# A change to a kernel

A Trainium2 kernel in Tile. Each change is traced through the code before it is run; then its result is given, and at the end why.

## The kernel

This version passes the check below. Lines that stand in the diff are not repeated here, as marked.

~~~python
from contextlib import ExitStack
import concourse.bass as bass
import concourse.tile as tile
from concourse import mybir
from concourse.masks import make_identity
from concourse._compat import with_exitstack
F32 = mybir.dt.float32
FR = mybir.dt.float32r
AF = mybir.ActivationFunctionType
ALU = mybir.AluOpType
ET = mybir.EngineType
AX = mybir.AxisListType
PSUM = bass.MemoryType.PSUM
X_A11, X_A12, X_A22, X_S1, X_S2, X_S3, X_S4 = range(7)
W_B11, W_B22, W_B21, W_T1, W_T2, W_T3, W_T4 = range(7)
PROD = {
    1: (X_A11, W_B11),
    2: (X_A12, W_B21),
    3: (X_S4, W_B22),
    4: (X_A22, W_T4),
    5: (X_S1, W_T1),
    6: (X_S2, W_T2),
    7: (X_S3, W_T3),
}
@with_exitstack
def kernel_body(
    ctx: ExitStack,
    tc: tile.TileContext,
    x: bass.AP,
    cx: bass.AP,
    Wq: bass.AP,
    bq: bass.AP,
    Wk: bass.AP,
    bk: bass.AP,
    Wv: bass.AP,
    bv: bass.AP,
    w_router: bass.AP,
    w_gating: bass.AP,
    w_gate: bass.AP,
    w_up: bass.AP,
    w_down: bass.AP,
    out: bass.AP,
):
    nc = tc.nc
    P = 128
    B, TQ, D = x.shape
    TK = cx.shape[1]
    E, _, FF = w_gate.shape
    KC = D // P
    NJ = FF // (2 * P)
    NT = B * TQ
    KT = 125
    NK = TK // KT
    G = 4
    GT = G * TQ
    NH = 2
    HT = NT // NH
    HB = B // NH
    N = HT // 2
    NTT = HT // P
    SCALE = 1.0 / 16.0
    EPS = 1e-5
# ... lines 63 to 78 stand in the diff
        n = 1
        for s in shape[1:]:
            n *= s
        v = t[: shape[0], :n]
# ... lines 83 to 89 stand in the diff
    make_identity(nc, ident)
    nhalf = cpool.tile([P, G], F32, name="nhalf")
# ... lines 92 to 129 stand in the diff
        nc.scalar.dma_start(wn[:, 0], Wq.rearrange("(c p) d -> p c d", p=P))
        nc.sync.dma_start(wn[:, 1], Wk.rearrange("(c p) d -> p c d", p=P))
        row(b_b[:, 0], bq)
# ... lines 133 to 144 stand in the diff
        for s in range(2):
            for j in range(KC):
                ps = psa([P, D], f"ps_w{s}{j}")
                for i in range(KC):
                    nc.tensor.transpose(
                        ps[:, i * P : (i + 1) * P], wn[:, s, i, j * P : (j + 1) * P], ident
                    )
                nc.scalar.copy(wT[:, s, j, :], ps)
    def join_weights():
        for i in range(KC):
            ps = psa([P, D], f"ps_m{i}")
            for j in range(KC):
                nc.tensor.matmul(
                    ps, wT[:, 0, j, i * P : (i + 1) * P], wT[:, 1, j, :],
                    start=(j == 0), stop=(j == KC - 1),
# ... lines 160 to 166 stand in the diff
                op0=ALU.mult, op1=ALU.add, accum_out=r_sb[:, i : i + 1],
            )
        nc.vector.tensor_tensor_reduce(
            out=junk, in0=b_b[:, 1], in1=b_b[:, 0], scale=1.0, scalar=0.0,
            op0=ALU.mult, op1=ALU.add, accum_out=bqk_b,
        )
    def join_key_bias():
        ps = psa([P, D], "ps_vb")
        for j in range(KC):
            nc.tensor.matmul(
                ps, bkb[:, j, :], wT[:, 0, j, :], start=(j == 0), stop=(j == KC - 1)
            )
        nc.vector.tensor_copy(v_b, ps)
    qkT = {}
    cs = {}
    def attn_group(g):
        xt = xg[g]
        st = spool.tile([TQ, G, nc.vector.BN_STATS_DIM], F32, tag="st4", name=f"sta{g}", bufs=2)
        mv = spool.tile([TQ, G, nc.vector.BN_AGGR_DIM], F32, tag="mv4", name=f"mva{g}", bufs=2)
# ... lines 186 to 219 stand in the diff
                    ps, m_sb[:, k, m * P : (m + 1) * P], xnT[:, k, :],
                    start=(k == 0), stop=(k == KC - 1),
                )
# ... lines 223 to 286 stand in the diff
                nc.tensor.matmul(
# ... lines 288 to 306 stand in the diff
        t0 = b * TQ
        while t0 < (b + 1) * TQ:
            tt, p0 = divmod(t0, P)
            n = min(P - p0, (b + 1) * TQ - t0)
            nc.sync.dma_start(acc[tt][p0 : p0 + n, :], x1[t0 - b * TQ : t0 - b * TQ + n, :])
            t0 += n
        st = spool.tile([TQ, nc.vector.BN_STATS_DIM], F32, tag="st1", name=f"stb{b}")
        mv = spool.tile([TQ, nc.vector.BN_AGGR_DIM], F32, tag="mv1", name=f"mvb{b}")
        nc.vector.bn_stats(st, x1)
        nc.vector.bn_aggr(mv, st)
# ... lines 317 to 375 stand in the diff
        nc.vector.reduce_sum(ps_, pr, axis=AX.X)
        nc.vector.tensor_scalar_add(ps_, ps_, 1e-9)
        nc.vector.reciprocal(ps_, ps_)
# ... lines 379 to 445 stand in the diff
        opening = t // 2 not in bk_
        if opening:
            gather(t // 2)
            bk_[t // 2] = psum(f"D{t // 2}", f"pd{h}_{e}_{t // 2}")
# ... lines 450 to 456 stand in the diff
            done.setdefault(t // 2, []).append((h, e, t, pd))
    def gather(bank, aside=False):
        if len(done.get(bank, ())) < min(2, NTT - 2 * bank):
            return
        for h, e, t, pd in done.pop(bank):
# ... lines 462 to 468 stand in the diff
                nc.vector.scalar_tensor_tensor(
                    acc[tt], pd, w, acc[tt], op0=ALU.mult, op1=ALU.add
                )
        if e == E - 1:
            t0 = (h * NTT + 2 * bank) * P
            a = accs[h, bank]
            nc.sync.dma_start(
# ... lines 476 to 485 stand in the diff
    def unwritten(d):
        n, _, _, fi, t = d[:5]
        halves = ((0,), (0, 1), (1,))[(t > 2) + (t > 3)]
        return n == newest[0] and any(f"hlo{T}{1 - fi}" in carry for T in halves)
    newest = [None]
    owed = [0]
    def fill(k, old_only=False):
        owed[0] += k
        while owed[0] and len(downs) > KEEP and not unwritten(downs[0]) and not (
            old_only and downs[0][0] == newest[0]
        ):
            down_group()
            owed[0] -= 1
# ... lines 499 to 508 stand in the diff
    def finish(*names):
        for name in names:
            if name in carry:
                carry.pop(name)()
    def parts(hid, blk):
        T, F = blk
        return [t[:, T * N : (T + 1) * N] for t in hid[F]]
    def keep_hidden(hid, blk):
        hi, lo = parts(hid, blk)
        s = sg[blk]
        nc.scalar.copy(hi, s)
        carry["hlo%d%d" % blk] = lambda: nc.vector.tensor_sub(lo, s, f(hi))
    def put_off(hid, blk, src):
        s = sg[blk]
        hi, lo = parts(hid, blk)
        carry["hf%d%d" % blk] = lambda: nc.vector.tensor_mul(s, s, src)
# ... lines 525 to 628 stand in the diff
        else:
            carry["silu01"] = lambda: silu(n, (0, 1), c12)
        if up:
            T_OF = (range(0, 3), range(4, NTT), range(3, 4))
            order = [(0, t) for t in T_OF[0]]
            order += [(1, t) for t in T_OF[1]]
            order += [(0, t) for t in T_OF[1]] + [(0, 3)]
            order += [(1, t) for t in T_OF[0]] + [(1, 3)]
            if n == len(steps) - 1:
                order.append(order.pop(order.index((0, NTT - 1))))
            seen = set()
# ... lines 640 to 679 stand in the diff
    nc.vector.tensor_copy(bkb, bk_c.unsqueeze(2).to_broadcast([P, KC, P]))
    join_biases()
    turn_weights()
    join_weights()
    go(groups[0], 2)
    batch(0, 2)
    go(groups[0], 2)
    join_key_bias()
    nc.scalar.copy(wv_hi, wv)
    nc.gpsimd.tensor_sub(wv_lo, wv, f(wv_hi))
    batch(1, 2)
    go(groups[0], 2)
    groups[1] = attn_group(1)
    go(groups[1], 3)
    batch(2, 2)
    batch(0)
# ... lines 696 to 805 stand in the diff
    "L0_ffn_w_down",
]
_OUTS = [((16, 112, 256), "float32")]
def kernel(**inputs):
    import numpy as _np
    import concourse.bacc as _bacc
    import concourse.tile as _tile
    from concourse import mybir as _mybir
    from concourse.bass_utils import run_bass_kernel_spmd as _run
    nc = _bacc.Bacc("TRN2", target_bir_lowering=False, num_devices=1)
    arrays, args = {}, []
    for name in _INS:
        a = _np.ascontiguousarray(inputs[name])
        arrays[f"in_{name}_dram"] = a
        args.append(
            nc.dram_tensor(
                f"in_{name}_dram", a.shape, _mybir.dt.from_np(a.dtype), kind="ExternalInput"
            ).ap()
        )
    for i, (shape, dtype) in enumerate(_OUTS):
        dt = _mybir.dt.from_np(_np.dtype(dtype))
        args.append(nc.dram_tensor(f"out_{i}_dram", shape, dt, kind="ExternalOutput").ap())
    with _tile.TileContext(nc) as tc:
        kernel_body(tc, *args)
    r = _run(nc, [arrays], core_ids=[0])
    got = tuple(r.results[0][f"out_{i}_dram"] for i in range(len(_OUTS)))
    return got[0]
~~~

## The check

Each version is built for the chip and then run in the instruction-level simulator with its race detector on. The run must end, and the outputs must be finite and agree with the reference within bounds. A version can fail by a data race, a semaphore race, a deadlock, NaN or inf, wrong values, a read of memory that it has not written, or a refusal by the build. The simulator fills memory that was never written with NaN and refuses most reads of bytes that still belong to an earlier tile. Tile gives a tile its slot at its first write; tiles of one tag take their slots in the order in which the code first writes them, while other ready work may be reordered; a deadlock over slots is found when the kernel is built.

## Change 1, to the kernel above

~~~diff
--- before.py
+++ after.py
@@ -63,16 +63,16 @@
     out_f = out.rearrange("b t d -> (b t) d")
     cpool = ctx.enter_context(tc.tile_pool(name="const", bufs=1))
     fpool = ctx.enter_context(tc.tile_pool(name="ffn", bufs=2))
-    apool = ctx.enter_context(tc.tile_pool(name="attn", bufs=2))
     spool = ctx.enter_context(tc.tile_pool(name="small", bufs=3))
     pspool = ctx.enter_context(tc.tile_pool(name="ps", bufs=1, space=PSUM))
+    ctx.enter_context(tc.manual_schedule(engines={ET.PE, ET.DVE, ET.Activation, ET.Pool}))
+    V, GP = nc.vector, nc.gpsimd
     PASSES = ((0, 0), (0, 1), (1, 0))
     def f(t):
         return t.bitcast(F32)
     def psum(tag, name):
         return pspool.tile([P, 512], F32, tag=tag, name=name)
-    TAGS_ALL = ["a", "A", "B", "C", "D0", "D1", "D2", "D3"]
-    tags = {"list": TAGS_ALL, "n": 0}
+    tags = {"list": ["A", "B", "C", "E", "D0", "D1", "D2", "D3"], "n": 0}
     def psa(shape, name):
         t = psum(tags["list"][tags["n"] % len(tags["list"])], name)
         tags["n"] += 1
@@ -83,7 +83,10 @@
         if len(shape) == 3:
             v = v.rearrange("p (a b) -> p a b", a=shape[1])
         return v
-    zero = fpool.tile([P, 256], F32, tag="y", name="zero", bufs=3)
+    BUFS = {"w": 8, "d": 4, "hhi": 4, "hlo": 4, "s": 11, "v1": 2, "raw": 3, "rawd": 2, "tt": 2, "y": 3}
+    def buf(tag, shape, name, dtype=F32):
+        return fpool.tile(shape, dtype, tag=tag, name=name, bufs=BUFS[tag])
+    zero = buf("y", [P, 256], "zero")
     nc.vector.memset(zero, 0.0)
     zero = zero.bitcast(mybir.dt.bfloat16)
     ident = cpool.tile([P, P], F32, name="ident")
@@ -92,38 +95,52 @@
     nc.vector.memset(nhalf, -0.5)
     warm = cpool.tile([P, G], F32, name="warm")
     nc.scalar.activation(warm, nhalf, AF.Exp)
-    xs_hi = [cpool.tile([P, N], FR, name=f"xs_hi{i}") for i in range(7)]
-    xs_lo = [cpool.tile([P, N], FR, name=f"xs_lo{i}") for i in range(7)]
-    x1T = cpool.tile([P, KC, HT], F32, name="x1T")
+    xs_hi = [[cpool.tile([P, N], FR, name=f"xs_hi{h}{i}") for i in range(7)] for h in range(NH)]
+    xs_lo = [[cpool.tile([P, N], FR, name=f"xs_lo{h}{i}") for i in range(7)] for h in range(NH)]
     pairs = [(h, b, min(2, NTT - 2 * b)) for h in range(NH) for b in range((NTT + 1) // 2)]
     accs = {(h, b): cpool.tile([P, n, D], F32, name=f"acc{h}{b}") for h, b, n in pairs}
     acc = [accs[h, b][:, i, :] for h, b, n in pairs for i in range(n)]
     cw = cpool.tile([P, NT // P, E], F32, name="cw")
-    wv_hi = cpool.tile([P, KC, D], FR, name="wv_hi")
-    wv_lo = cpool.tile([P, KC, D], FR, name="wv_lo")
-    m_sb = cpool.tile([P, KC, D], F32, name="m_sb")
     r_sb = cpool.tile([P, KC], F32, name="r_sb")
-    bv_b = cpool.tile([P, D], F32, name="bv_b")
-    v_b = cpool.tile([P, D], F32, name="v_b")
     bqk_b = cpool.tile([P, 1], F32, name="bqk_b")
     wr = cpool.tile([P, KC, 2 * E], F32, name="wr")
+    WF = 2 * 7 * P
+    wide = [buf("w", [P, WF], f"wide{i}") for i in range(7)]
+    qk_b = [wide[0][:, i * KC * GT : (i + 1) * KC * GT] for i in range(2)]
+    late = [wide[i] for i in (3, 1, 2)]
+    xg_b = [t[:TQ, : G * D] for t in late]
+    ctx_b = [t[:KT, G * D : G * D + NK * D] for t in late]
+    xnT_b = wide[4][:, : KC * GT]
+    x1_b = [wide[4][:TQ, KC * GT + i * D : KC * GT + (i + 1) * D] for i in range(3)]
+    x1T = [wide[5 + h].rearrange("p (k t) -> p k t", k=KC) for h in range(NH)]
+    wn = buf("d", [P, 2, KC, D], "wn")
+    wT = buf("d", [P, 2, KC, D], "wT")
+    wv_b = buf("d", [P, 2, KC, D], "wv_b", FR)
+    wv_hi, wv_lo = wv_b[:, 0], wv_b[:, 1]
+    mix = buf("d", [P, 4, D], "mix")
+    m_sb, bv_b, v_b = mix[:, :KC], mix[:, KC], mix[:, KC + 1]
+    b_b = buf("rawd", [P, 2, D], "b_b")
+    wv = buf("rawd", [P, KC, D], "wv")
+    bk_c = spool.tile([P, KC], F32, tag="bk_c", name="bk_c", bufs=1)
+    junk = cpool.tile([P, D], F32, name="junk")
+    bkb = buf("y", [P, D], "bkb").rearrange("p (k q) -> p k q", k=KC)
     xg = {}
     ctxs = {}
     def load_x(g):
-        t = apool.tile([TQ, G, D], F32, tag="xg", name=f"xg{g}", bufs=3)
+        t = xg_b[g % 3].rearrange("t (b d) -> t b d", b=G)
         nc.sync.dma_start(t, x[g * G : (g + 1) * G].rearrange("b t d -> t b d"))
         xg[g] = t
-    def load_ctx(b, pool=apool, tag="ctx", bufs=2):
-        t = pool.tile([KT, NK, D], F32, tag=tag, name=f"ctx{b}", bufs=bufs)
-        nc.sync.dma_start(t, cx[b].rearrange("(c p) d -> p c d", p=KT))
+    CB = 11
+    def load_ctx(b):
+        i = b % CB
+        if i < 8:
+            t = buf(("hhi", "hlo")[i % 2], [KT, NK, D], f"ctx{b}")
+        else:
+            t = ctx_b[i - 8].rearrange("p (c d) -> p c d", c=NK)
+        src = cx[b].rearrange("(p c) d -> p c d", c=NK)
+        nc.sync.dma_start(t[:TQ], src[:TQ])
+        nc.sync.dma_start(t[TQ:], src[TQ:])
         ctxs[b] = t
-    wn = fpool.tile([P, 2, KC, D], F32, tag="hhi", name="wn", bufs=4)
-    wT = fpool.tile([P, 2, KC, D], F32, tag="hlo", name="wT", bufs=4)
-    bk_c = spool.tile([P, KC], F32, tag="bk_c", name="bk_c", bufs=1)
-    b_b = fpool.tile([P, 2, D], F32, tag="dhi", name="b_b", bufs=2)
-    bkb = fpool.tile([P, D], F32, tag="y", name="bkb", bufs=3)
-    bkb = bkb.rearrange("p (k q) -> p k q", k=KC)
-    wv = fpool.tile([P, KC, D], F32, tag="rawd", name="wv", bufs=2)
     def load_weights():
         def row(t, v):
             nc.sync.dma_start(t, v.rearrange("(o d) -> o d", o=1).to_broadcast([P, D]))
@@ -133,12 +150,12 @@
         with nc.allow_non_contiguous_dma(reason="bias columns"):
             nc.sync.dma_start(bk_c, bk.rearrange("(c p) -> p c", p=P))
         row(b_b[:, 1], bk)
-        ctx_early(0)
-        ctx_early(1)
+        load_ctx(0)
+        load_ctx(1)
         row(bv_b, bv)
-        ctx_early(2)
+        load_ctx(2)
         nc.sync.dma_start(wv, Wv.rearrange("(c p) d -> p c d", p=P))
-        ctx_early(3)
+        load_ctx(3)
         nc.sync.dma_start(wr[:, :, :E], w_router.rearrange("(c p) e -> p c e", p=P))
         nc.sync.dma_start(wr[:, :, E:], w_gating.rearrange("(c p) e -> p c e", p=P))
     def turn_weights():
@@ -160,7 +177,6 @@
                 )
             nc.scalar.copy(m_sb[:, i, :], ps)
     def join_biases():
-        junk = apool.tile([P, D], F32, tag="junk", name="junkb", bufs=1)
         for i in range(KC):
             nc.vector.tensor_tensor_reduce(
                 out=junk, in0=wn[:, 1, i, :], in1=b_b[:, 0], scale=1.0, scalar=0.0,
@@ -186,34 +202,34 @@
         rs = spool.tile([TQ, G], F32, tag="rs4", name=f"rsa{g}", bufs=2)
         for i in range(G):
             if i % 2 == 0:
-                yield "rest", 1
+                yield
             nc.vector.bn_stats(st[:, i, :], xt[:, i, :])
             nc.vector.bn_aggr(mv[:, i, :], st[:, i, :])
         nc.vector.tensor_scalar_add(rs, mv[:, :, 1], EPS)
         nc.gpsimd.tensor_tensor(rs, rs, nhalf[:TQ, :G], op=ALU.pow)
-        xn = apool.tile([TQ, G, D], F32, tag="xn", name=f"xn{g}", bufs=1)
+        xn2 = [buf("tt", [TQ, 2, D], f"xn{g}_{i}") for i in range(2)]
+        xn = [xn2[i // 2][:, i % 2, :] for i in range(G)]
         for i in range(G):
             if i % 2 == 0:
-                yield "rest", 1
+                yield
             nc.vector.tensor_scalar(
-                xn[:, i, :], xt[:, i, :], mv[:, i, 0:1], rs[:, i : i + 1],
+                xn[i], xt[:, i, :], mv[:, i, 0:1], rs[:, i : i + 1],
                 op0=ALU.subtract, op1=ALU.mult,
             )
             nc.gpsimd.tensor_add(xt[:, i, :], xt[:, i, :], bv_b[:TQ])
-        xnT = apool.tile([P, KC, GT], F32, tag="xnT", name=f"xnT{g}", bufs=1)
+        xnT = xnT_b.rearrange("p (k t) -> p k t", k=KC)
         c = spool.tile([TQ, G], F32, tag="c", name=f"c{g}", bufs=2)
-        junk = apool.tile([TQ, D], F32, tag="junk", name=f"junk{g}", bufs=1)
         for k in range(KC):
-            yield "end", None
+            yield
             ps = psa([P, GT], f"ps_xT{g}_{k}")
             for i in range(G):
                 nc.tensor.transpose(
-                    ps[:, i * TQ : (i + 1) * TQ], xn[:, i, k * P : (k + 1) * P], ident[:TQ, :TQ]
+                    ps[:, i * TQ : (i + 1) * TQ], xn[i][:, k * P : (k + 1) * P], ident[:TQ, :TQ]
                 )
             nc.scalar.copy(xnT[:, k, :], ps)
-        qk = apool.tile([P, KC, GT], F32, tag="qkT", name=f"qkT{g}")
+        qk = qk_b[g % 2].rearrange("p (k t) -> p k t", k=KC)
         for m in range(KC):
-            yield "end", None
+            yield
             ps = psa([P, GT], f"ps_qk{g}_{m}")
             for k in range(KC):
                 nc.tensor.matmul(
@@ -223,64 +239,50 @@
             nc.scalar.activation(qk[:, m, :], ps, AF.Identity, bias=r_sb[:, m : m + 1])
             for i in range(2 * m, 2 * m + 2):
                 nc.vector.tensor_tensor_reduce(
-                    out=junk, in0=xn[:, i, :], in1=v_b[:TQ], scale=1.0, scalar=0.0,
+                    out=junk[:TQ], in0=xn[i], in1=v_b[:TQ], scale=1.0, scalar=0.0,
                     op0=ALU.mult, op1=ALU.add, accum_out=c[:, i : i + 1],
                 )
         nc.vector.tensor_scalar(c, c, bqk_b[:TQ], None, op0=ALU.add)
         cs[g] = c
         qkT[g] = qk
-    def attn_batch(b, spread):
+    def attn_batch(b):
         g, i = divmod(b, G)
         ct = ctxs[b]
-        if spread:
-            t = apool.tile([P, KC, TK], F32, tag="ctT", name=f"ctT{b}", bufs=1)
-            ctT = [t[:, k, :] for k in range(KC)]
-        else:
-            ctT = [tmp("s", f"ctT{b}_{k}", 11)[:, :TK] for k in range(KC)]
+        ctT = [buf("s", [P, TK], f"ctT{b}_{k}") for k in range(KC)]
         for k in range(KC):
-            yield (("end", 1), ("mid", 0))[k]
             ps = psa([P, TK], f"ps_cT{b}_{k}")
             for c in range(NK):
                 nc.tensor.transpose(
                     ps[:, c * KT : (c + 1) * KT], ct[:, c, k * P : (k + 1) * P], ident[:KT, :KT]
                 )
             nc.scalar.copy(ctT[k], ps)
-        yield "end", 0
-        while g not in qkT:
-            yield "end", 0
+            yield
         sc = psa([TQ, TK], f"ps_s{b}")
         for k in range(KC):
             nc.tensor.matmul(
                 sc, qkT[g][:, k, i * TQ : (i + 1) * TQ], ctT[k],
                 start=(k == 0), stop=(k == KC - 1),
             )
-        if spread:
-            yield "head", 1
         mx = spool.tile([TQ, 1], F32, tag="mx", name=f"mx{b}")
         nc.vector.reduce_max(mx, sc, axis=AX.X)
         cb = cs[g][:, i : i + 1]
         nc.vector.tensor_scalar(mx, mx, cb, None, op0=ALU.add)
         nb = spool.tile([TQ, 1], F32, tag="nb", name=f"nb{b}")
         nc.vector.tensor_scalar(nb, cb, mx, SCALE, op0=ALU.subtract, op1=ALU.mult)
-        yield "act", 1
-        p = apool.tile([TQ, TK], F32, tag="p", name=f"p{b}")
+        yield
+        p = buf("s", [TQ, TK], f"p{b}")
         l = spool.tile([TQ, 1], F32, tag="l", name=f"l{b}")
         nc.scalar.activation(p, sc, AF.Exp, bias=nb, scale=SCALE, accum_out=l)
-        if spread:
-            nc.scalar.activation(warm, nhalf, AF.Silu)
-        yield "end", 1
-        pT = apool.tile([KT, NK, TQ], F32, tag="pT", name=f"pT{b}")
+        yield
+        pT = buf("s", [KT, NK, TQ], f"pT{b}")
         ps = psa([KT, NK, TQ], f"ps_pT{b}")
         for c in range(NK):
             nc.tensor.transpose(ps[:, c, :], p[:, c * KT : (c + 1) * KT], ident[:TQ, :TQ])
-        if spread:
-            yield "act", 0
         nc.scalar.copy(pT, ps)
         rl = spool.tile([TQ, 1], F32, tag="rl", name=f"rl{b}")
         nc.vector.reciprocal(rl, l)
-        yield "mid", 0
-        aT_hi = apool.tile([P, KC, TQ], FR, tag="aT_hi", name=f"aTh{b}", bufs=1)
-        aT_lo = apool.tile([P, KC, TQ], FR, tag="aT_lo", name=f"aTl{b}", bufs=1)
+        yield
+        aT = buf("v1", [P, 2, KC, TQ], f"aT{b}", FR)
         ps = psa([P, KC, TQ], f"ps_aT{b}")
         for k in range(KC):
             for c in range(NK):
@@ -288,19 +290,17 @@
                     ps[:, k, :], ct[:, c, k * P : (k + 1) * P], pT[:, c, :],
                     start=(c == 0), stop=(c == NK - 1),
                 )
-        nc.scalar.copy(aT_hi, ps)
-        nc.vector.tensor_sub(aT_lo, ps, f(aT_hi))
-        yield "end", 1
+        nc.scalar.copy(aT[:, 0], ps)
+        nc.vector.tensor_sub(aT[:, 1], ps, f(aT[:, 0]))
+        yield
         po = psa([TQ, D], f"ps_o{b}")
         for k in range(KC):
             for s, (a, w) in enumerate(PASSES):
                 nc.tensor.matmul(
-                    po, (aT_hi, aT_lo)[a][:, k, :], (wv_hi, wv_lo)[w][:, k, :],
+                    po, aT[:, a, k, :], (wv_hi, wv_lo)[w][:, k, :],
                     start=(k == 0 and s == 0), stop=(k == KC - 1 and s == 2),
                 )
-        if spread or b >= HB:
-            yield "rest", 0
-        x1 = apool.tile([TQ, D], F32, tag="x1", name=f"x1_{b}", bufs=2)
+        x1 = x1_b[b % 3]
         nc.vector.scalar_tensor_tensor(
             x1, po, rl, xg[g][:, i, :], op0=ALU.mult, op1=ALU.add
         )
@@ -317,59 +317,63 @@
         rs = spool.tile([TQ, 1], F32, tag="rs1", name=f"rsb{b}")
         nc.vector.tensor_scalar_add(rs, mv[:, 1:2], EPS)
         nc.gpsimd.tensor_tensor(rs, rs, nhalf[:TQ, :1], op=ALU.pow)
-        yield "tail", 0
-        x1n = apool.tile([TQ, D], F32, tag="x1n", name=f"x1n{b}", bufs=2)
+        yield
+        x1n = buf("y", [TQ, D], f"x1n{b}")
         nc.vector.tensor_scalar(x1n, x1, mv[:, 0:1], rs, op0=ALU.subtract, op1=ALU.mult)
-        yield "mid", 1
+        yield
         ps = psa([P, KC, TQ], f"ps_x1T{b}")
         for k in range(KC):
             nc.tensor.transpose(ps[:, k, :], x1n[:, k * P : (k + 1) * P], ident[:TQ, :TQ])
-        cols = slice((b % HB) * TQ, (b % HB + 1) * TQ)
-        nc.scalar.copy(x1T[:, :, cols], ps)
-    def blocks_of_x(c0, c1):
-        return [x1T[:, k, s * N + c0 : s * N + c1] for s in range(2) for k in range(KC)]
-    def split_x(i, src, c0, c1, eng):
-        nc.scalar.copy(xs_hi[i][:, c0:c1], src)
-        eng.tensor_sub(xs_lo[i][:, c0:c1], src, f(xs_hi[i][:, c0:c1]))
-    def logits(ps, *tiles):
-        for j in tiles:
+        h, at = divmod(b, HB)
+        nc.scalar.copy(x1T[h][:, :, at * TQ : (at + 1) * TQ], ps)
+        yield
+    def blocks_of_x(h, c0, c1):
+        return [x1T[h][:, k, s * N + c0 : s * N + c1] for s in range(2) for k in range(KC)]
+    def split_x(h, i, src, c0, c1, eng):
+        nc.scalar.copy(xs_hi[h][i][:, c0:c1], src)
+        eng.tensor_sub(xs_lo[h][i][:, c0:c1], src, f(xs_hi[h][i][:, c0:c1]))
+    def sums(b, eng):
+        h = b // HB
+        c0 = (b % HB - HB // 2) * TQ
+        c1 = c0 + TQ
+        a11, a12, a21, a22 = blocks_of_x(h, c0, c1)
+        t = buf("s", [P, 4, TQ], f"sx{b}")
+        s1, s2, s3, s4 = (t[:, i, :] for i in range(4))
+        nc.vector.tensor_add(s1, a21, a22)
+        nc.vector.tensor_sub(s2, s1, a11)
+        split_x(h, X_S2, s2, c0, c1, eng)
+        nc.vector.tensor_sub(s3, a11, a21)
+        split_x(h, X_S1, s1, c0, c1, eng)
+        nc.vector.tensor_sub(s4, a12, s2)
+        split_x(h, X_S3, s3, c0, c1, eng)
+        split_x(h, X_A22, a22, c0, c1, eng)
+        split_x(h, X_S4, s4, c0, c1, eng)
+    def route(h):
+        ps = psa([P, NTT, 2 * E], f"ps_lg{h}")
+        for j in range(NTT):
             for k in range(KC):
                 nc.tensor.matmul(
-                    ps[:, j, :], x1T[:, k, j * P : (j + 1) * P], wr[:, k, :],
+                    ps[:, j, :], x1T[h][:, k, j * P : (j + 1) * P], wr[:, k, :],
                     start=(k == 0), stop=(k == KC - 1),
                 )
-    def route(h):
-        if h == 0:
-            ps = psum("D3", "ps_lg0")[:, : NTT * 2 * E].rearrange("p (j s) -> p j s", j=NTT)
-            logits(ps, *range(0, 2))
-            yield
-            logits(ps, *range(2, 3))
-            yield "act", 0
-            logits(ps, *range(3, 5))
-            yield "end", 0
-            logits(ps, *range(5, NTT))
-        else:
-            yield "mid", 1
-            ps = psa([P, NTT, 2 * E], "ps_lg1")
-            logits(ps, *range(0, 4))
-            yield "end", 1
-            logits(ps, *range(4, NTT))
+            if j == 3:
+                yield
         lg = spool.tile([P, NTT, 2, E], F32, tag="lg", name=f"lg{h}", bufs=1)
         nc.scalar.copy(lg, ps.rearrange("p j (s e) -> p j s e", s=2))
-        yield "rest", 1
         mx = spool.tile([P, NTT, 2], F32, tag="lmx", name=f"lmx{h}", bufs=1)
         nc.vector.reduce_max(mx, lg, axis=AX.X)
         nc.vector.tensor_sub(lg, lg, mx.unsqueeze(3).to_broadcast([P, NTT, 2, E]))
-        yield "act", 1
+        yield
         nc.scalar.activation(lg[:, :, 0, :], lg[:, :, 0, :], AF.Exp)
         nc.scalar.activation(lg[:, :, 1, :], lg[:, :, 1, :], AF.Exp, scale=10.0)
-        nc.scalar.activation(warm, nhalf, AF.Silu)
-        yield "rest", 1
+        if h == NH - 1:
+            nc.scalar.activation(warm, nhalf, AF.Silu)
+        yield
         sm = spool.tile([P, NTT, 2], F32, tag="lsm", name=f"lsm{h}", bufs=1)
         nc.vector.reduce_sum(sm, lg, axis=AX.X)
         nc.vector.reciprocal(sm, sm)
         nc.vector.tensor_mul(lg, lg, sm.unsqueeze(3).to_broadcast([P, NTT, 2, E]))
-        yield "rest", 1
+        yield
         pr = spool.tile([P, NTT, E], F32, tag="lpr", name=f"lpr{h}", bufs=1)
         nc.vector.tensor_mul(pr, lg[:, :, 0, :], lg[:, :, 1, :])
         ps_ = spool.tile([P, NTT], F32, tag="lps", name=f"lps{h}", bufs=1)
@@ -379,67 +383,84 @@
         nc.vector.tensor_mul(
             cw[:, h * NTT : (h + 1) * NTT, :], pr, ps_.unsqueeze(2).to_broadcast([P, NTT, E])
         )
-    steps = [(h, e, j, m) for h in range(NH) for e in range(E) for j in range(NJ) for m in range(2)]
+        yield
+    steps = [(e, h, j, m) for e in range(E) for h in range(NH) for j in range(NJ) for m in range(2)]
+    PER = 2 * NJ
+    NW = E * PER
     wts = {}
     wds = {}
     raws = {}
-    def load_raw(n):
-        if n >= len(steps) or n in raws:
-            return
-        h, e, j, m = steps[n]
-        src = (w_gate, w_up)[m]
+    rawds = {}
+    tts = {}
+    def load_raw(k):
+        e, i = divmod(k, PER)
+        j, m = divmod(i, 2)
         fs = slice(2 * j * P, (2 * j + 2) * P)
-        raw = fpool.tile([P, 4, P], F32, tag="raw", name=f"raw{n}", bufs=4)
+        raw = buf("raw", [P, 4, P], f"raw{k}")
         nc.sync.dma_start(
             raw.rearrange("p (k s) f -> p k (s f)", k=KC),
-            src[e, :, fs].rearrange("(k p) f -> p k f", p=P),
+            (w_gate, w_up)[m][e, :, fs].rearrange("(k p) f -> p k f", p=P),
         )
-        rd = None
-        if m == 1:
-            rd = fpool.tile([P, 2, D], F32, tag="rawd", name=f"rawd{n}", bufs=2)
-            nc.sync.dma_start(rd, w_down[e, fs, :].rearrange("(s p) d -> p s d", p=P))
-        raws[n] = (raw, rd)
-    def load_t(n):
-        if n >= len(steps):
-            return
-        load_raw(n)
-        raw = raws[n][0]
-        b12, b11, b22, b21 = (raw[:, i, :] for i in range(4))
-        tt = fpool.tile([P, 4, P], F32, tag="tt", name=f"tt{n}", bufs=2)
+        raws[k] = raw
+    def load_rawd(q):
+        e, j = divmod(q, NJ)
+        fs = slice(2 * j * P, (2 * j + 2) * P)
+        rawds[q] = buf("rawd", [P, 2, D], f"rawd{q}")
+        nc.sync.dma_start(rawds[q], w_down[e, fs, :].rearrange("(s p) d -> p s d", p=P))
+    def load_t(k):
+        b12, b11, b22, b21 = (raws[k][:, i, :] for i in range(4))
+        tt = buf("tt", [P, 4, P], f"tt{k}")
         t1, t2, t3, t4 = (tt[:, i, :] for i in range(4))
         nc.gpsimd.tensor_sub(t1, b12, b11)
         nc.gpsimd.tensor_sub(t3, b22, b12)
         nc.gpsimd.tensor_sub(t2, b22, t1)
         nc.gpsimd.tensor_sub(t4, b21, t2)
-        hi = fpool.tile([P, 7, P], FR, tag="whi", name=f"whi{n}", bufs=3)
-        lo = fpool.tile([P, 7, P], FR, tag="wlo", name=f"wlo{n}", bufs=3)
-        wts[n] = (hi, lo)
-        tts[n] = tt
-    def wparts(n):
-        return ((slice(0, 3), raws[n][0][:, 1:4]), (slice(3, 7), tts[n]))
-    def load_hi(n, part):
-        if n < len(steps):
-            d, w = wparts(n)[part]
-            nc.scalar.copy(wts[n][0][:, d], w)
-    def load_lo(n):
-        if n < len(steps) and n not in ready:
-            ready.add(n)
-            for d, w in wparts(n):
-                nc.gpsimd.tensor_sub(wts[n][1][:, d], w, f(wts[n][0][:, d]))
-    ready = set()
-    tts = {}
-    def load_d(n):
-        rd = raws[n][1]
-        dhi = fpool.tile([P, 2, D], FR, tag="dhi", name=f"dhi{n}", bufs=2)
-        dlo = fpool.tile([P, 2, D], FR, tag="dlo", name=f"dlo{n}", bufs=2)
-        nc.scalar.copy(dhi, rd)
-        nc.gpsimd.tensor_sub(dlo, rd, f(dhi))
-        wds[n] = (dhi, dlo)
+        tts[k] = tt
+    def wparts(k):
+        return ((slice(0, 3), raws[k][:, 1:4]), (slice(3, 7), tts[k]))
+    def load_hi(k, part):
+        if k not in wts:
+            t = buf("w", [P, 2, 7, P], f"w{k}", FR)
+            wts[k] = (t[:, 0], t[:, 1])
+        d, w = wparts(k)[part]
+        nc.scalar.copy(wts[k][0][:, d], w)
+    def load_lo(k):
+        for d, w in wparts(k):
+            nc.gpsimd.tensor_sub(wts[k][1][:, d], w, f(wts[k][0][:, d]))
+    def load_d(q):
+        t = buf("d", [P, 2, 2, D], f"wd{q}", FR)
+        nc.scalar.copy(t[:, 0], rawds[q])
+        nc.gpsimd.tensor_sub(t[:, 1], rawds[q], f(t[:, 0]))
+        wds[q] = (t[:, 0], t[:, 1])
+    todo = {}
+    def plan(n, what, k):
+        todo.setdefault((n, what), []).append(k)
+    for k in range(NW):
+        e, i = divmod(k, PER)
+        if e == 0:
+            n = i - 2
+            plan(n - 1, "raw", k)
+        else:
+            n = 2 * PER * (e - 1) + PER + (2, 4, 6, 7, 8, 10, 12, 13)[i]
+            plan(n - 2, "raw", k)
+        plan(n if e == 0 else n - 1, "t", k)
+        plan(n, "hi", k)
+        plan(n + 1, "lo", k)
+    for q in range(E * NJ):
+        e, j = divmod(q, NJ)
+        n = 2 * j + 1 if e == 0 else 2 * PER * (e - 1) + PER + 2 * j + 7
+        plan(n - 3, "rawd", q)
+        plan(n, "d", q)
+    def due(n, what, *more):
+        for k in todo.pop((n, what), ()):
+            {"raw": load_raw, "rawd": load_rawd, "t": load_t, "lo": load_lo, "d": load_d,
+             "hi": load_hi}[what](k, *more)
     downs = []
     banks = {}
     done = {}
     def down_group():
-        n, h, e, fi, t, hs, first, last = downs.pop(0)
+        n, h, q, fi, t, hs, first, last = downs.pop(0)
+        e = q // NJ
         if (h, e) not in banks:
             banks[(h, e)] = {}
         bk_ = banks[(h, e)]
@@ -450,7 +471,7 @@
         pd = bk_[t // 2][:, (t % 2) * D : (t % 2 + 1) * D]
         for s, (a, w) in enumerate(PASSES):
             nc.tensor.matmul(
-                pd, hs[a][:, t * P : (t + 1) * P], wds[n][w][:, fi, :],
+                pd, hs[a][:, t * P : (t + 1) * P], wds[q][w][:, fi, :],
                 start=(opening and s == 0), stop=(last and s == 2), skip_group_check=True,
             )
         if last:
@@ -462,7 +483,7 @@
             tt = h * NTT + t
             w = cw[:, tt, e : e + 1]
             if aside:
-                y = fpool.tile([P, D], F32, tag="y", name=f"y{h}_{e}_{t}", bufs=3)
+                y = buf("y", [P, D], f"y{h}_{e}_{t}")
                 nc.scalar.activation(y, pd, AF.Copy, scale=w)
                 nc.gpsimd.tensor_add(acc[tt], acc[tt], y)
             else:
@@ -476,10 +497,12 @@
                 out_f[t0 : t0 + a.shape[1] * P, :].rearrange("(t p) d -> p t d", p=P), a
             )
     def prod(n, ps, i, start, stop):
+        e, h, j, m = steps[n]
+        w_ = wts[e * PER + 2 * j + m]
         xi, wi = PROD[i]
         for s, (w, a) in enumerate(PASSES):
             nc.tensor.matmul(
-                ps, wts[n][w][:, wi, :], (xs_hi, xs_lo)[a][xi],
+                ps, w_[w][:, wi, :], (xs_hi, xs_lo)[a][h][xi],
                 start=(start and s == 0), stop=(stop and s == 2), skip_group_check=True,
             )
     KEEP = 6
@@ -499,10 +522,10 @@
         if len(downs) <= KEEP:
             owed[0] = 0
     sg = {}
-    def tmp(tag, n, bufs=1):
-        return fpool.tile([P, N], F32, tag=tag, name=f"{tag}_{n}", bufs=bufs)
+    def tmp(tag, n):
+        return buf(tag, [P, N], f"{tag}_{n}")
     def silu(n, blk, src):
-        s = tmp("s", f"{n}s", 11) if blk == (0, 0) else src
+        s = tmp("s", f"{n}s") if blk == (0, 0) else src
         nc.scalar.activation(s, src, AF.Silu)
         sg[blk] = s
     carry = {}
@@ -525,104 +548,92 @@
         carry["hhi%d%d" % blk] = lambda: nc.scalar.copy(hi, s)
         carry["hlo%d%d" % blk] = lambda: nc.vector.tensor_sub(lo, s, f(hi))
     waiting = []
-    def offer(place, kind):
-        for it in waiting:
-            if it[1][0] == place and it[1][1] in (kind, None):
-                it[1] = next(it[0], None)
-                if it[1] is None:
-                    waiting.remove(it)
-                return
-    def background(gen):
-        waiting.append([gen, next(gen)])
-    def step(n, new_x=None):
-        h, e, j, m = steps[n]
+    def offer(n=1):
+        while n and waiting:
+            try:
+                next(waiting[0])
+                n -= 1
+            except StopIteration:
+                waiting.pop(0)
+    def step(n):
+        e, h, j, m = steps[n]
         up = m == 1
-        load_raw(n + 3)
-        load_t(n + 2)
-        load_lo(n + 1)
+        for what in ("lo", "raw", "rawd", "t"):
+            due(n, what)
+        hi_now = list(todo.get((n, "hi"), ()))
+        todo.pop((n, "hi"), None)
+        def hi(part):
+            for k in hi_now:
+                load_hi(k, part)
         if up:
             hid = [
                 (
-                    fpool.tile([P, HT], FR, tag="hhi", name=f"hhi{n}_{F}", bufs=4),
-                    fpool.tile([P, HT], FR, tag="hlo", name=f"hlo{n}_{F}", bufs=4),
+                    buf("hhi", [P, HT], f"hhi{n}_{F}", FR),
+                    buf("hlo", [P, HT], f"hlo{n}_{F}", FR),
                 )
                 for F in range(2)
             ]
-        def renew(*blocks):
-            if new_x:
-                for k in blocks:
-                    new_x(k)
-        pa, pb, pc = (psum(t, f"p{t}{n}")[:, :N] for t in "ABC")
-        finish("hf10", "hf01", "lo_S3")
+        pa, pb, pc, pe = (psum(t, f"p{t}{n}")[:, :N] for t in "ABCE")
+        finish("hf10", "hf01")
         if up:
             finish("hlo11")
             gather(1)
-        offer("head", m)
+        offer()
         prod(n, pa, 1, True, False)
-        v1 = tmp("v1", n, 2)
+        v1 = tmp("v1", n)
         nc.scalar.copy(v1, pa)
         finish("silu01", "hhi10", "hhi01")
-        offer("act", m)
-        renew("A11")
-        prod(n, pb, 6, True, False)
-        w16 = tmp("s", f"{n}w", 11)
+        offer()
+        prod(n, pb, 6, True, True)
+        w16 = tmp("s", f"{n}w")
         nc.vector.tensor_add(w16, v1, pb)
         if up:
             finish("hlo10")
             newest[0] = n
-            finish("lo_A11")
         else:
             finish("hlo00", "hlo01")
             gather(2, True)
-        load_hi(n + 2, 0)
-        renew("S2")
+        hi(0)
         prod(n, pc, 5, True, False)
         fill(1, not up)
         prod(n, pa, 2, False, True)
         if up:
             nc.vector.tensor_mul(sg[(0, 0)], sg[(0, 0)], pa)
-            load_hi(n + 2, 1)
-            load_d(n)
-            renew("S1")
+            hi(1)
+            due(n, "d")
         else:
             silu(n, (0, 0), pa)
             gather(3, True)
-            load_hi(n + 2, 1)
-        prod(n, pb, 7, False, False)
-        u3 = tmp("s", f"{n}u", 11)
-        nc.vector.tensor_add(u3, v1, pb)
-        c22 = u3
+            hi(1)
+        prod(n, pe, 7, True, True)
+        u3 = tmp("s", f"{n}u")
+        nc.vector.tensor_add(u3, w16, pe)
+        c22 = tmp("s", f"{n}c22")
         nc.vector.tensor_add(c22, u3, pc)
-        crowded = any(it[1] == ("rest", 0) for it in waiting)
-        offer("rest", m)
+        offer()
         fill(2)
-        offer("mid", m)
+        offer()
         fill(1)
         if up:
             keep_hidden(hid, (0, 0))
-            renew("A12")
         else:
-            gather(0, crowded)
+            gather(0)
             silu(n, (1, 1), c22)
-        prod(n, pb, 4, False, True)
-        c21 = tmp("s", f"{n}c", 11)
-        nc.vector.tensor_add(c21, v1, pb)
+        prod(n, pb, 4, True, True)
+        c21 = u3
+        nc.vector.tensor_add(c21, u3, pb)
         if up:
             nc.vector.tensor_mul(sg[(1, 1)], sg[(1, 1)], c22)
             keep_hidden(hid, (1, 1))
-            finish("lo_S1")
-            offer("tail", m)
-            renew("S3", "A22")
         else:
             silu(n, (1, 0), c21)
-            offer("tail", m)
+        offer()
         fill(2)
         prod(n, pc, 3, False, True)
         c12 = w16
         nc.vector.tensor_add(c12, w16, pc)
         fill(1)
-        offer("end", m)
-        renew("S4")
+        offer()
         if up:
             for blk, src in (((1, 0), c21), ((0, 1), c12)):
                 put_off(hid, blk, src)
@@ -640,40 +651,44 @@
             for F, t in order:
                 last = j == NJ - 1 and t in seen
                 seen.add(t)
-                downs.append((n, h, e, 1 - F, t, hid[F], j == 0, last))
-    ctx.enter_context(tc.manual_schedule(engines={ET.PE, ET.DVE, ET.Activation, ET.Pool}))
-    V, GP = nc.vector, nc.gpsimd
+                downs.append((n, h, e * NJ + j, 1 - F, t, hid[F], j == 0, last))
     WARM = 8
-    idle = psum("a", "idle")
+    idle = psum("A", "idle")
     def go(gen, n=1):
         for _ in range(n):
             next(gen, None)
-    def ctx_early(b):
-        load_ctx(b, fpool, ("hhi", "hlo")[b % 2], 4)
-    FIRST = HB + 2
-    start = [max(0, 2 * b - 2) for b in range(FIRST)]
+    start = [max(0, 2 * b - 2) for b in range(B)]
+    LAST = start[B - 1] + 8
     load_x(0)
     load_weights()
     load_x(1)
-    ctx_early(4)
+    load_ctx(4)
     load_x(2)
+    for b in range(5, CB):
+        load_ctx(b)
     groups = {0: attn_group(0)}
     batches = {}
-    at = [0] * FIRST
+    at = [0] * B
     def batch(b, n=1):
         if at[b] == 0:
-            batches[b] = attn_batch(b, False)
-            next(batches[b])
+            batches[b] = attn_batch(b)
         go(batches[b], n)
         at[b] += n
     def tick(t, order=(3, 4, 2, 5, 6, 0, 1, 8, 7)):
         for s in order:
-            for b in range(FIRST):
-                if t - start[b] == s == at[b] and not (b >= HB and s == 8):
+            for b in range(B):
+                if t - start[b] == s == at[b]:
                     batch(b)
-        for b in range(5, FIRST):
-            if t == start[b] - 4:
-                ctx_early(b)
+        for b in range(CB, B):
+            if t == start[b - CB] + 6:
+                load_ctx(b)
+        for b in range(B):
+            if b % HB >= HB // 2 and t == start[b] + 8:
+                sums(b, GP)
+            if b % HB == HB // 2 - 1 and t == start[b] + 9:
+                h = b // HB
+                for i in range(2):
+                    split_x(h, (X_A11, X_A12)[i], blocks_of_x(h, 0, N)[i], 0, N, GP)
     for _ in range(WARM):
         nc.tensor.matmul(idle, zero[:, :P], zero, start=True, stop=True)
     go(groups[0], 3)
@@ -696,110 +711,62 @@
     batch(1)
     batch(3, 2)
     batch(2)
-    a_sum = []
-    for tag in ("whi", "wlo"):
-        t = fpool.tile([P, 2, N], F32, tag=tag, name=f"sx{tag}", bufs=3)
-        a_sum += [t[:, 0, :], t[:, 1, :]]
-    def sums(b, eng):
-        c0 = (b - HB // 2) * TQ
-        c1 = c0 + TQ
-        a11, a12, a21, a22 = blocks_of_x(c0, c1)
-        s1, s2, s3, s4 = (t[:, c0:c1] for t in a_sum)
-        nc.vector.tensor_add(s1, a21, a22)
-        nc.vector.tensor_sub(s2, s1, a11)
-        split_x(X_S2, s2, c0, c1, eng)
-        nc.vector.tensor_sub(s3, a11, a21)
-        split_x(X_S1, s1, c0, c1, eng)
-        nc.vector.tensor_sub(s4, a12, s2)
-        split_x(X_S3, s3, c0, c1, eng)
-        split_x(X_A22, a22, c0, c1, eng)
-        split_x(X_S4, s4, c0, c1, eng)
-    last = start[HB - 1] + 8
-    tags["list"] = [t for t in TAGS_ALL if t != "D3"]
-    router = route(0)
-    for t in range(3, last - 1):
-        if t == last - 2:
-            go(router)
-        tick(t, (6, 4, 2, 0, 8) if t == last - 2 else (3, 4, 2, 5, 6, 0, 1, 8, 7))
+    T_STEP = LAST - 4
+    routers = [route(h) for h in range(NH)]
+    for t in range(3, T_STEP):
+        tick(t)
         go(groups[1], {3: 2, 5: 1, 6: 1, 7: 2}.get(t, 0))
-        if t == 8:
-            groups[2] = attn_group(2)
-        if 8 <= t <= 15:
-            go(groups[2], 2 if t == 8 else 1)
-        if t in (6, 8):
-            load_t(t // 2 - 3)
-        if t in (9, 11):
-            load_hi(t // 2 - 4, 0)
-            load_hi(t // 2 - 4, 1)
-        if t == 10:
-            load_lo(0)
+        for g in (2, 3):
+            if t == 8 * g - 8:
+                groups[g] = attn_group(g)
+            if 8 * g - 8 <= t <= 8 * g - 1:
+                go(groups[g], 2 if t == 8 * g - 8 else 1)
         if t == 11:
             load_x(3)
-        if t in (12, 14):
-            i = t // 2 - 6
-            split_x((X_A11, X_A12)[i], blocks_of_x(0, N)[i], 0, N, GP)
-        if t in (last - 5, last - 3):
-            sums(HB - 4 + (t - last + 5) // 2, GP)
-    tick(last - 1, (3,))
-    sums(HB - 2, GP)
-    tick(last - 1, (7,))
-    tick(last - 1, (5, 4, 6))
-    go(router)
-    tick(last, (8,))
-    sums(HB - 1, V)
-    tick(last)
-    tags["list"] = ["D2"]
-    def second_half():
-        yield "mid", 0
-        yield from batches[HB + 1]
-        for b in range(FIRST, B):
-            if b + 1 < B:
-                load_ctx(b + 1)
-            yield from attn_batch(b, True)
-        yield from route(1)
-        yield from sums_later()
-    def sums_later():
-        a11, a12, a21, a22 = blocks_of_x(0, N)
-        for i in range(2):
-            t = apool.tile([P, KC, GT], F32, tag="qkT", name=f"sx{i}b")
-            a_sum[2 * i], a_sum[2 * i + 1] = t[:, 0, :], t[:, 1, :]
-        s1, s2, s3, s4 = a_sum
-        for o, u, v, op in (
-            (s1, a21, a22, ALU.add), (s2, s1, a11, ALU.subtract),
-            (s3, a11, a21, ALU.subtract), (s4, a12, s2, ALU.subtract),
-        ):
-            if o is not s2 and o is not s4:
-                yield "rest", 1
-            nc.gpsimd.tensor_tensor(o, u, v, op=op)
-    def new_x(name):
-        a11, a12, a21, a22 = blocks_of_x(0, N)
-        s1, s2, s3, s4 = a_sum
-        i, src = {
-            "A11": (X_A11, a11), "A12": (X_A12, a12), "A22": (X_A22, a22), "S1": (X_S1, s1),
-            "S2": (X_S2, s2), "S3": (X_S3, s3), "S4": (X_S4, s4),
-        }[name]
-        nc.scalar.copy(xs_hi[i], src)
-        if name in ("A11", "S1", "S3"):
-            carry["lo_" + name] = lambda: V.tensor_sub(xs_lo[i], src, f(xs_hi[i]))
-        else:
-            GP.tensor_sub(xs_lo[i], src, f(xs_hi[i]))
-    load_ctx(FIRST)
-    per_half = len(steps) // NH
+        if start[HB - 1] + 9 <= t:
+            go(routers[0])
+        if t == 12:
+            due(-3, "raw")
+            due(-2, "raw")
+            due(-2, "rawd")
+        if t in (25, 27):
+            due((t - 25) // 2 - 2, "t")
+        if t == 28:
+            due(-1, "raw")
+        if t == 29:
+            for part in range(2):
+                load_hi(0, part)
+            todo.pop((-2, "hi"))
+        if t == 31:
+            due(-1, "lo")
+    def rest():
+        for t in range(T_STEP, LAST + 1):
+            for s in (3, 4, 2, 5, 6, 0, 1, 8, 7):
+                for b in range(B):
+                    if t - start[b] == s == at[b]:
+                        batch(b)
+                        yield
+            for b in (B - 3, B - 2, B - 1):
+                if t == start[b] + 8:
+                    sums(b, GP)
+                    yield
+        yield from routers[1]
+    tags["list"] = ["D0", "D1", "D2", "D3"]
+    waiting.append(rest())
+    for part in range(2):
+        load_hi(1, part)
+    todo.pop((-1, "hi"))
     for n in range(len(steps)):
-        if n == 0:
-            waiting += [[router, ("act", 0)], [batches[HB], ("rest", 0)]]
-            background(second_half())
-            background(attn_group(3))
+        step(n)
         if n == 1:
-            tags["list"] = ["a"]
-        assert not (waiting and n == per_half - 1)
-        step(n, new_x if n == per_half - 1 else None)
+            offer(99)
     KEEP = 0
     finish("hlo00", "hf10", "hlo11", "hhi10", "hf01", "hhi01", "hlo10", "hlo01")
     while downs:
         down_group()
         for bank in range(4):
             gather(bank)
+    assert not todo, todo
 _INS = [
     "x", "ctx_1024", "L0_xattn_Wq", "L0_xattn_bq", "L0_xattn_Wk", "L0_xattn_bk", "L0_xattn_Wv",
     "L0_xattn_bv", "L0_ffn_w_router", "L0_ffn_w_gating", "L0_ffn_w_gate", "L0_ffn_w_up",
~~~

### Trace

1. Hunks in order.
- Pools: apool goes, manual_schedule is entered at the top, PSUM tag "a" becomes "E".
- BUFS and buf() appear. xs_hi/xs_lo are doubled per half. Seven "wide" tiles in tag "w" carry qk, x, ctx 8-10, xnT, x1 and x1T. "d" holds wn, wT, wv_b, mix.
- load_ctx: rows regrouped as "(p c) d", two DMAs, 11 places.
- attn_group: xn in "tt". attn_batch: ctT, p, pT in "s", aT in "v1", x1 in wide4, x1n in "y".
- sums, route: per half. steps: e outer, h inner. load_* driven by plan/due.
- down_group and prod index by q and k. step: new bank pe, algebra of u3, c22, c21.
- Driver: all 16 batches ticked, rest() spread over steps 0 and 1.

2. Space, in bytes per partition (P=128, D=256, TQ=112, HT=896, N=448). "w" 8×7168=57344; "d" 4×4096=16384; "hhi"+"hlo" 28672; "s" 11×1792=19712; "v1" 3584; "raw" 6144; "rawd" 4096; "tt" 4096; "y" 3072; xs 28×1792=50176; acc 14×1024=14336. The sum is 207616. Small tiles: ident 512, junk 1024, and with E=8 about 700 more in cpool, about 1900 in spool. That gives near 211800 against about 208 KiB, which is what the Trainium skill's SBUF page leaves on trn2. E is not printed, so this margin is thin but not broken by the printed lines.

3. PSUM: tags A, B, C, E, D0-D3, eight banks at bufs=1. Each fits.

4. ctx_b ends at 1024+768=1792, x1_b at 896+768=1664, x1T needs 2×896=1792, qk_b ends at 1792; WF=1792. None runs over.

5. Generator counts. attn_batch yields twice in the k loop, then after scores, exp, pT, aT, x1, x1n, transpose: segments 0-8. batch() no longer primes, which matches the missing leading yield. The prologue leaves at[0]=at[1]=3 at t=3, at[2]=3 (next at t=5), at[3]=2 (next at t=6). Group 0 runs 3+2+2+2=9 segments, group 2 nine in t=8..15, group 3 nine in t=16..23. Batch 8 (start 14) reads qkT[2] at t=16, batch 12 (start 22) reads qkT[3] at t=24. Both exist by then.

6. Can a held score bank be reissued before its exp? Segment 2 falls on even ticks after 4; then come 6, 0, 8, one group bank, one router bank: five allocations, below eight. In the next tick segment 3 is first. Batch 2's early scores see two allocations at t=4, then exp at t=5. The router bank taken at t=21 sees at most six before its second part at t=22. No cycle there.

7. Tag "w". Seven wides plus w0 (t=29) fill eight slots. w1 is written before step 0, while rest() still reads wide3 (x of group 3), wide4 and wide6. Is there a free slot? wide1 ends with batch 9 (t=21), wide5 with routers[0] and sums (t≤22), wide2 with batch 11 (t=26), wide0 with batch 15's scores (t=30). Four are free, for w1, w2 (step 0), w3 (step 1) and one spare. The offers of step 1 and `offer(99)` after it free wide3, 4, 6 for w5-w7. This needs a slot taken from any free one rather than by strict rotation; allocation is from a free pool.

8. Later weights. w0-w7 now live through h=1, steps 8-15. w8 is written at step 10 (w0 ended at 8), w9 at 12, w11 at 15 (w3 ended at 11), w12 at 16 (w4 ended at 12), w15 at 21. First uses are 16, 17, 19, 20, 23, each after its lo. raw live sets: at step 14 three (loaded 12, 13, 14), equal to its three buffers. tt: at step 15 lo comes first in `for what in ("lo", "raw", "rawd", "t")`, so two are live.

9. "d" and "rawd". load_d runs at 1, 3, 5, 7, taking wn, wT, then wv_b and mix after rest. q=4 at step 15 needs q=0's downs: step 9's 14 groups drain by step 12. `due(n, "d")` sits under up, and every planned n is odd. rawd 2 loads at step 2, after load_d(0).

10. Leftover todo. Keys -3, -2, -1 for raw, rawd, t, lo are fired at t=12, 25, 27, 28, 31; the two hi keys are popped. The assert finds nothing.

11. "hhi"/"hlo": ctx 11-15 load at t=6, 6, 8, 10, 12, each after the aT segment of ctx 0-4 (t=5, 5, 7, 9, 11). At step 1, ctx15 is the only one possibly live in hhi, and its last read is the fifth offer of step 0. Two slots for hid are free.

12. "s": is c22 a tile too many? Gate: w, s, u, c22; up: w, u, c22. Seven per pair, and a following gate makes eleven at worst. hlo10, the last reader of the old c21, precedes u3 in the up step. In steps 0 and 1, pT15 and three sx tiles join. By step 2 `finish("hf10", "hf01")` frees up's w and u, so a free slot exists for c22.

13. Algebra. v1=M1, pa=M1+M2, w16=M1+M6, u3=w16+M7, c22=u3+M5, c21=u3+M4, c12=w16+M5+M3. Earlier pb held 6+7+4 added to v1: the same sums. pb restarts with start=True after w16 has read it, an order Tile tracks. u3 is read for c22 before it is overwritten.

14. Half 1. Splits of A11 and A12 at t=29 read batches 8-11, the last copied at t=28. sums 12 at t=30; sums 13-15 in rest at 32, 34, 36. The columns of x1T[1] that each reads are written before it; prod first reads h=1 at step 8. cw for half 1 is written by offer(99).

15. rest() uses banks D0-D3, while down_group first opens one in step 2, since downs is empty until step 1 ends. No overlap.

16. The key permutation "(p c) d" applies to scores and values alike, so softmax sums agree. t[:112] and t[112:] write all 125 rows.

17. New operands: Pool instructions read only SBUF; aT keeps float32r on both halves; partition starts of compute operands are 0.

18. Weighing: no fault was followed to its end. The riskiest new access is load_hi(1) writing into a former wide slot; the batch 9 and half 0 lines close it, given a free-pool choice. Residual risk lies in slot cycles and in the thin SBUF margin. The forecast is a pass.

Verdict before the run: it passes the check (chance of passing: 77 in 100).

### Result

The version passed the check. It also gave the right result on a Trainium2 chip.

## Why change 1 passed

A near version deadlocked:

~~~text
DeadlockException: Deadlock detected!
Tile rawd6_2828 (needed by I-2829, InstDMACopy from kernel.py::409) is waiting for a slot of tag 'rawd' of pool 'ffn' (bufs=2); all of that tag's slots are held by rawd4_2521, rawd5_2670.
Tile raw13_2826 (needed by I-2827, InstDMACopy from kernel.py::400) is waiting for a slot of tag 'raw' of pool 'ffn' (bufs=3); all of that tag's slots are held by raw10_2519, raw11_2592, raw12_2668.
Tile tt12_2746 (needed by I-2747, InstTensorTensor from kernel.py::414) is waiting for a slot of tag 'tt' of pool 'ffn' (bufs=2); all of that tag's slots are held by tt10_2594, tt11_2672.
[cut]
~~~

From that version to this one:

~~~diff
--- before.py
+++ after.py
@@ -559,5 +559,5 @@
         e, h, j, m = steps[n]
         up = m == 1
-        for what in ("raw", "rawd", "t", "lo"):
+        for what in ("lo", "raw", "rawd", "t"):
             due(n, what)
         hi_now = list(todo.get((n, "hi"), ()))
@@ -747,5 +747,5 @@
                         batch(b)
                         yield
-            for b in (B - 2, B - 1):
+            for b in (B - 3, B - 2, B - 1):
                 if t == start[b] + 8:
                     sums(b, GP)
~~~

The version holds at the two-buffer tag `tt`, and it could most easily have broken at step 15. The eight-entry tuple puts `hi` for k = 10, 11, 12 at steps 14, 15, 16. `plan(n if e == 0 else n - 1, "t", k)` therefore writes tt10, tt11, tt12 at steps 13, 14, 15, and `plan(n + 1, "lo", k)` puts the last reader of tt10 at step 15 too, that of tt11 at 16.

Here `for what in ("lo", "raw", "rawd", "t")` issues `load_lo(10)` before `load_t(12)`, so tt10 can be released first. Both are `nc.gpsimd` work, and Pool is listed in `manual_schedule`.

In the near version `"t"` preceded `"lo"`. tt12 then waited on tt10 and tt11, whose releasing reads stood behind it on Pool. The message says exactly that: tt12_2746 waits on tt10_2594 and tt11_2672.

The other two lines likely follow from the same block. raw10 also needs `load_lo(10)`, and rawd4 needs the Pool subtract of `load_d(4)`, both later on Pool. The deciding rule, a slot is freed only after its last reader and Pool keeps the written order, comes from the code and the message together; the cut lines could have named the closing pair.

The trace in hindsight. Step 8 decided it, with "tt: at step 15 lo comes first in" and two tiles live. Step 18 ranked `load_hi(1)` as the riskiest access, yet the near run shows the order inside step 15 was the tighter place. Steps 2 and 4 took E = 8 and NK = 3, which are not printed, and step 7 assumed that any free slot may be taken. The pass settles the space margin, the slot cycles of `w`, `s`, `raw` and `tt`, and the score-bank reuse in this build; the separate chip run gave the right result.

To carry over. When prefetch loads share an in-order engine with the reads that release their tag's slots, count the live tiles at each step and check that the releasing read is written before the load that needs its slot.
